# A change to a kernel

A Trainium2 kernel in Tile for eight cores. Each change is traced through the code before it is run; then its result is given, and at the end why.

## The inputs

From the reference program:

~~~python
kernel_name = 'mk_adaln_d1_jaxref_r8_4522d5'
~~~

The reference program's inputs, by name, type and shape, before any split over the cores:

~~~text
L0_attn_x: bfloat16 [4, 512, 128]
L0_attn_Wq: bfloat16 [128, 128]
L0_attn_bq: bfloat16 [128]
L0_attn_Wk: bfloat16 [128, 128]
L0_attn_bk: bfloat16 [128]
L0_attn_Wv: bfloat16 [128, 128]
L0_attn_bv: bfloat16 [128]
L0_attn_Wo: bfloat16 [128, 128]
L0_attn_bo: bfloat16 [128]
L0_attn_gamma: bfloat16 [128]
L0_attn_beta: bfloat16 [128]
L0_ffn_gate_w: bfloat16 [128, 8]
L0_ffn_gate_b: bfloat16 [8]
L0_ffn_w1: bfloat16 [8, 128, 512]
L0_ffn_b1: bfloat16 [8, 512]
L0_ffn_w2: bfloat16 [8, 512, 128]
L0_ffn_b2: bfloat16 [8, 128]
L0_ffn_ln_g: bfloat16 [128]
L0_ffn_ln_b: bfloat16 [128]
L0_c: bfloat16 [4, 128]
L0_wmod: bfloat16 [128, 768]
~~~

## The kernel

This version passes the check below.

~~~python
import numpy as np
import ml_dtypes
from concourse import mybir
import concourse.bass as bass
import concourse.tile as tile
F = mybir.ActivationFunctionType
A = mybir.AluOpType
ET = mybir.EngineType
BF = mybir.dt.bfloat16
F32 = mybir.dt.float32
GROUPS = [list(range(8))]
EPS = 1e-5
TEMP = 0.9
SCALE = 1.0 / float(np.sqrt(8.0))
NEG = -1.0e37
def input_shard_spec():
    return {
        "L0_attn_x": (("core_a", "core_b"), None, None),
        "L0_c": (("core_a", "core_b"), None),
    }
def _consts():
    p = np.arange(128)
    ident = np.eye(128)
    ones_v = np.zeros((128, 4, 32))
    for v in range(4):
        ones_v[:, v, 8 * v : 8 * v + 8] = 1.0
    qmask = np.zeros((128, 4))
    for v in range(4):
        qmask[:, v] = (p // 8) % 4 == v
    ind = np.zeros((128, 4, 128))
    for c in range(4):
        ind[c, c] = ind[32 + c, c] = 1.0
    return np.concatenate([ident, qmask, ones_v.reshape(128, 128), ind.reshape(128, 512)], axis=1)
def _masks():
    p = np.arange(128)
    kc, kp = p // 64, p % 64
    q = np.arange(64)
    return np.stack([np.where(2 * kp[:, None] + kc[:, None] <= 2 * q[None, :] + par, 0.0, NEG) for par in range(2)])
def kernel(tc, ins, outs):
    nc = tc.nc
    x, out = ins["L0_attn_x"], outs[0]
    w1, w2 = ins["L0_ffn_w1"], ins["L0_ffn_w2"]
    P = 128
    cst_np = _consts().astype(ml_dtypes.bfloat16)
    NCST = cst_np.shape[1]
    cst_d = nc.inline_tensor(cst_np, name="cst")
    msk_d = nc.inline_tensor(_masks().astype(ml_dtypes.bfloat16), name="msk")
    idf_d = nc.inline_tensor(np.eye(128, dtype=np.float32), name="idf")
    with (
        tc.sbuf_pool(name="c", bufs=1) as cp,
        tc.sbuf_pool(name="wk", bufs=2) as wk,
        tc.sbuf_pool(name="big", bufs=3) as bp,
        tc.psum_pool(name="ps", bufs=1) as pp,
        tc.manual_schedule(engines={ET.PE, ET.Activation, ET.DVE, ET.Pool, ET.SP}),
    ):
        def ps_S():
            return pp.tile([P, 1024], F32, name="S", tag="S", bufs=2)
        def ps_m(shape, dt=F32, name="m"):
            return pp.tile(shape, dt, name=name, tag="m", bufs=2)
        def sb(shape, dt, name):
            return cp.tile(shape, dt, name=name)
        fin = [sb([P, 128], BF, f"fin{t}") for t in range(2)]
        every = [sb([P, 8, 128], BF, f"every{t}") for t in range(2)]
        xa = sb([P, 2, 256], BF, "xa")
        cst = sb([P, NCST], BF, "cst")
        ccol = sb([P, 1], BF, "ccol")
        bq = sb([P, 1], F32, "bq")
        mask = sb([P, 64], BF, "mask")
        wq, wkk, wv, wo = (sb([P, 128], BF, n) for n in ("wq", "wkk", "wv", "wo"))
        wmod = sb([P, 768], BF, "wmod")
        bv = sb([P, 128], BF, "bv")
        rows = sb([P, 4, 128], BF, "rows")
        bo = sb([1, 128], BF, "bo")
        gwf = sb([P, 8], F32, "gwf")
        gbr = sb([P, 8], F32, "gbr")
        b1t = sb([36, 4, 128], BF, "b1t")
        b2 = sb([8, 128], BF, "b2")
        w1s = sb([P, 8, 512], BF, "w1s")
        w2s = sb([P, 8, 4, 128], BF, "w2s")
        idf = sb([P, 128], F32, "idf")
        xo = sb([P, 2, 128], BF, "xo")
        def rowb(name):
            return ins[name][:].partition_broadcast(P)
        def colv(ap):
            return ap.rearrange("(p o) -> p o", o=1)
        nc.scalar.preload_act_table_set("natural_log_exp_and_others")
        nc.sync.dma_start(out=xa[:], in_=x[0].rearrange("(h p c) d -> p h (c d)", h=2, c=2))
        nc.scalar.dma_start(out=ccol[:], in_=colv(ins["L0_c"][0, :]))
        nc.scalar.dma_start(out=wmod[:], in_=ins["L0_wmod"][:, :])
        nc.scalar.dma_start(out=cst[:, 0:260], in_=cst_d[:, 0:260])
        pid_sp = nc.sync.partition_id()
        par_sp = pid_sp % 2
        nc.sync.dma_start(out=mask[:].unsqueeze(1), in_=msk_d.rearrange("r k q -> k r q")[:, bass.ds(par_sp, 1), :])
        nc.gpsimd.dma_start(out=wkk[:], in_=ins["L0_attn_Wk"][:, :])
        nc.gpsimd.dma_start(out=wq[:], in_=ins["L0_attn_Wq"][:, :])
        nc.gpsimd.dma_start(out=bq[:], in_=colv(ins["L0_attn_bq"][:]))
        nc.gpsimd.dma_start(out=wv[:], in_=ins["L0_attn_Wv"][:, :])
        nc.gpsimd.dma_start(out=bv[:], in_=rowb("L0_attn_bv"))
        nc.sync.dma_start(out=rows[:, 0, :], in_=rowb("L0_attn_gamma"))
        nc.sync.dma_start(out=rows[:, 1, :], in_=rowb("L0_attn_beta"))
        xv = x[0].rearrange("(t p r) d -> p t r d", t=2, r=2)
        nc.sync.dma_start(out=xo[:].unsqueeze(2), in_=xv[:, :, bass.ds(par_sp, 1), :])
        nc.sync.dma_start(out=wo[:], in_=ins["L0_attn_Wo"][:, :])
        nc.sync.dma_start(out=bo[:], in_=ins["L0_attn_bo"][:].rearrange("(o d) -> o d", o=1))
        nc.sync.dma_start(out=w1s[:], in_=w1[:, :, :].rearrange("e d f -> d e f"))
        nc.sync.dma_start(out=cst[0:36, 260:], in_=cst_d[0:36, 260:])
        b1v = ins["L0_ffn_b1"][:, :].rearrange("(g h) (c p) -> h c g p", h=2, c=4)
        for hh in range(2):
            nc.sync.dma_start(out=b1t[32 * hh : 32 * hh + 4], in_=b1v[hh])
        nc.sync.dma_start(out=idf[:], in_=idf_d[:, :])
        nc.sync.dma_start(out=b2[:], in_=ins["L0_ffn_b2"][:, :])
        nc.gpsimd.dma_start(out=gwf[:], in_=ins["L0_ffn_gate_w"][:, :])
        nc.gpsimd.dma_start(out=gbr[:], in_=rowb("L0_ffn_gate_b"))
        nc.sync.dma_start(out=rows[:, 2, :], in_=rowb("L0_ffn_ln_g"))
        nc.sync.dma_start(out=rows[:, 3, :], in_=rowb("L0_ffn_ln_b"))
        nc.sync.dma_start(out=w2s[:], in_=w2[:, :, :].rearrange("e (c p) d -> p e c d", c=4))
        ident = cst[:, 0:128]
        qmask = cst[:, 128:132]
        onesv = cst[:, 132:260].rearrange("p (v m) -> p v m", v=4)
        ind = cst[:, 260:772]
        dz = sb([P, 512], BF, "dz")
        nc.vector.memset(dz[:], 0.0)
        epst = sb([P, 1], F32, "epst")
        nc.vector.memset(epst[:], EPS)
        vz = sb([P, 4, 544], BF, "vz")
        nc.vector.memset(vz[:], 0.0)
        ones = sb([1, 128], BF, "ones")
        nc.vector.memset(ones[:], 1.0)
        zt = [sb([P, 128], BF, f"zt{t}") for t in range(2)]
        mhalf = sb([P, 2], F32, "mhalf")
        nc.vector.memset(mhalf[:], -0.5)
        warm = pp.tile([P, 512], F32, name="warm", tag="O", bufs=1)
        def dummy(n):
            for _ in range(n):
                nc.tensor.matmul(warm[:], dz[:, 0:128], dz[:], start=True, stop=True)
        pid_pe = nc.tensor.partition_id()
        par_pe = pid_pe % 2
        dummy(6)
        def ln_stats(src, n, tag):
            st = wk.tile([P, n, 6], F32, name="st" + tag)
            for i in range(n):
                nc.vector.bn_stats(st[:, i, :], src(i))
            return st
        def ln_aggr(st, n, tag):
            mv = wk.tile([P, n, 2], F32, name="mv" + tag)
            for i in range(n):
                nc.vector.bn_aggr(mv[:, i, :], st[:, i, :])
            return mv
        def ln_rows(src, n, tag):
            return ln_aggr(ln_stats(src, n, tag), n, tag)
        def rstd_act(mv, n, tag):
            ln = wk.tile([P, n], F32, name="ln" + tag)
            rs = wk.tile([P, n], F32, name="rs" + tag)
            nc.scalar.activation(ln[:], mv[:, :, 1], F.Ln, bias=epst[:])
            nc.scalar.activation(rs[:], ln[:], F.Exp, scale=-0.5)
            return rs
        def rstd_pool(mv, n, tag):
            rs = wk.tile([P, n], F32, name="rs" + tag)
            ve = wk.tile([P, n], F32, name="ve" + tag)
            nc.vector.tensor_scalar(ve[:], mv[:, :, 1], EPS, None, op0=A.add)
            nc.gpsimd.tensor_tensor(rs[:], ve[:], mhalf[:, 0:n], op=A.pow)
            return rs
        hT = sb([P, 2, 2, 2, 64], BF, "hT")
        kT = sb([P, 2, 2, 128], BF, "kT")
        qT = sb([P, 4, 2, 128], BF, "qT")
        cf = sb([P, 4], F32, "cf")
        silu = sb([P, 1], BF, "silu")
        modc = sb([P, 4], F32, "modc")
        pm = ps_m([P, 4], name="pm")
        sa, ca1, sbc, cb1 = (modc[:, i : i + 1] for i in range(4))
        def xrow(h):
            return lambda i: xa[:, h, 128 * i : 128 * i + 128]
        def z_op(z, h, mv, rs):
            for i in range(2):
                nc.vector.tensor_scalar(z[:, i, :], xrow(h)(i), mv[:, i, 0:1], rs[:, i : i + 1], op0=A.subtract, op1=A.mult)
        nc.scalar.activation(cf[:, 0:1], ccol[:], F.Exp, scale=-1.0)
        mv0 = ln_rows(xrow(0), 2, "a0")
        nc.vector.tensor_scalar(cf[:, 1:2], cf[:, 0:1], 1.0, None, op0=A.add)
        rs0 = rstd_act(mv0, 2, "a0")
        nc.vector.reciprocal(cf[:, 2:3], cf[:, 1:2])
        nc.vector.tensor_tensor(silu[:], ccol[:], cf[:, 2:3], op=A.mult)
        for i, ch in enumerate((0, 1, 3, 4)):
            nc.tensor.matmul(pm[:, i : i + 1], wmod[:, 128 * ch : 128 * ch + 128], silu[:], start=True, stop=True)
        z0 = wk.tile([P, 2, 128], BF, name="z")
        z_op(z0, 0, mv0, rs0)
        nc.vector.tensor_copy(modc[:, 0::2], pm[:, 0::2])
        nc.vector.tensor_scalar(modc[:, 1::2], pm[:, 1::2], 1.0, None, op0=A.add)
        def h_half(h, z):
            pt = ps_m([P, 2, 128], BF, name="pt")
            for i in range(2):
                nc.tensor.transpose(pt[:, i, :], z[:, i, :], ident)
            nc.vector.tensor_scalar(
                hT[:, h].rearrange("d j c i -> d c j i"), pt[:].rearrange("d c (j i) -> d c j i", j=2), ca1, sa, op0=A.mult, op1=A.add
            )
        def fill(ap, k, start=True):
            for i in range(k):
                nc.tensor.matmul(ap, dz[:, 0:128], dz[:, 0 : ap.shape[-1]], start=start and i == 0, stop=True, skip_group_check=True)
        def k_half(h, eng, k=0):
            pk = ps_m([P, 256], name="pk")
            fill(pk[:], k)
            nc.tensor.matmul(pk[:], wkk[:], hT[:, h].rearrange("d j c i -> d (j c i)"), start=True, stop=True)
            if eng == "act":
                nc.scalar.activation(kT[:, h].rearrange("d c p -> d (c p)"), pk[:], F.Copy)
            else:
                nc.vector.tensor_copy(kT[:, h].rearrange("d c p -> d (c p)"), pk[:])
        def q_half(h):
            pq = ps_m([P, 128], name="pq")
            hv = hT[:, h].rearrange("d j c i -> d j (c i)")
            nc.tensor.matmul(pq[:].rearrange("e (j i) -> e j i", j=2), wq[:], hv[:, :, bass.ds(par_pe * 64, 64)], start=True, stop=True)
            nc.vector.scalar_tensor_tensor(
                qT[:, :, h, :],
                pq[:].unsqueeze(1).to_broadcast([P, 4, 128]),
                bq[:],
                qmask.unsqueeze(2).to_broadcast([P, 4, 128]),
                op0=A.add,
                op1=A.mult,
            )
        def v_half(h):
            pv = ps_m([P, 2, 128], name="pv")
            for i in range(2):
                nc.tensor.matmul(pv[:, i, :], hT[:, h, i].rearrange("d c i -> d (c i)"), wv[:], start=True, stop=True)
            for i in range(2):
                dst = vz[:, 2 * h + i, :].rearrange("p (v x) -> p v x", x=136)[:, :, 0:128].rearrange("p v (g m) -> p v g m", g=4)[:, :, :, 0:8]
                nc.vector.tensor_tensor(
                    dst,
                    pv[:, i, :].rearrange("p (g v d) -> p v g d", g=4, v=4),
                    bv[:].rearrange("p (g v d) -> p v g d", g=4, v=4),
                    op=A.add,
                )
        vzm = vz[:, :, 0:512].rearrange("p j (v g m) -> p j v g m", v=4, g=4)
        h_half(0, z0)
        dummy(1)
        st1 = ln_stats(xrow(1), 2, "a1")
        k_half(0, "act")
        q_half(0)
        steps = [(t, j, gp) for t in range(2) for j in range(2 + 2 * t) for gp in range(2)]
        S_of, P_of, O_of = {}, {}, {}
        def width(t, j):
            return 64 if j == 2 * t + 1 else 128
        def alloc_S(n):
            t, j, gp = steps[n]
            w = width(t, j)
            diag = j >= 2 * t
            S = ps_S()
            if w == 128:
                Sv = S[:].rearrange("k (g v q) -> k g v q", g=2, v=4)
            else:
                Sv = S[:].rearrange("k (g x) -> k g x", g=2)[:, :, 0:256].rearrange("k g (v q) -> k g v q", v=4)
            if diag:
                for g2 in range(2):
                    nc.tensor.matmul(
                        Sv[:, g2, :, 0:64], ident, mask[:].unsqueeze(1).to_broadcast([P, 4, 64]), start=True, stop=False, skip_group_check=True
                    )
            S_of[n] = Sv
        def emit_S(n):
            t, j, gp = steps[n]
            w = width(t, j)
            q0 = 128 - w
            diag = j >= 2 * t
            if n not in S_of:
                alloc_S(n)
            Sv = S_of[n]
            for g2 in range(2):
                g = 2 * gp + g2
                lh = kT[32 * g : 32 * g + 32, j // 2, j % 2, :]
                nc.tensor.matmul(Sv[:, g2], lh, qT[32 * g : 32 * g + 32, :, t, q0:], start=not diag, stop=True, skip_group_check=True)
        def emit_exp(n):
            t, j, gp = steps[n]
            w = width(t, j)
            pT = bp.tile([P, 2, 4, w], BF, name="pT", tag=f"pT{w}", bufs=4)
            nc.scalar.activation(pT[:], S_of.pop(n), F.Exp, scale=SCALE)
            P_of[n] = pT
        def emit_PV(t, j, n, k):
            w = width(t, j)
            q0 = 128 - w
            if j == 0:
                O_of[t] = (
                    pp.tile([P, 128], F32, name="po", tag="O", bufs=1),
                    pp.tile([P, 512], F32, name="psm", tag="Sm", bufs=1),
                )
            po, psm = O_of[t]
            pts = [P_of.pop(n - 1), P_of.pop(n)]
            fill(psm[:, 128:512], k, j == 0)
            last = j == 2 * t + 1
            for v in range(4):
                st = j == 0 and v == 0
                en = last and v == 3
                for g in range(4):
                    nc.tensor.matmul(
                        po[32 * g : 32 * g + 32, q0:], vzm[:, j, v, g, :], pts[g // 2][:, g % 2, v, :], start=st, stop=en, skip_group_check=True
                    )
                for g in range(4):
                    nc.tensor.matmul(
                        psm[32 * g : 32 * g + 32, q0:128], onesv[:, v, :], pts[g // 2][:, g % 2, v, :], start=st, stop=en, skip_group_check=True
                    )
        G1 = sb([P, 128], F32, "G1")
        B1 = sb([P, 128], F32, "B1")
        G3 = sb([P, 128], F32, "G3")
        B3 = sb([P, 128], F32, "B3")
        xb = sb([P, 2, 128], F32, "xb")
        x1 = sb([P, 2, 128], F32, "x1")
        x1b = sb([P, 2, 128], F32, "x1b")
        pg = sb([P, 2, 8], F32, "pg")
        pgT = sb([8, 2, 128], BF, "pgT")
        acc = [sb([P, 128], F32, f"acc{t}") for t in range(2)]
        sg = sb([P, 2, 128], F32, "sg")
        gg = sb([P, 2, 128], F32, "gg")
        gr = sb([P, 2, 128], F32, "gr")
        silub = sb([P, 128], BF, "silub")
        silo = sb([P, 128], BF, "silo")
        def mod_rows_a():
            nc.gpsimd.tensor_tensor(cf[:, 3:4], ccol[:], cf[:, 2:3], op=A.mult)
            nc.gpsimd.tensor_copy(silub[:], cf[:, 3:4].to_broadcast([P, 128]))
            nc.gpsimd.tensor_tensor(silo[:], cf[:, 3:4].to_broadcast([P, 128]), silub[:], op=A.subtract)
        def mod_rows_b():
            pr = ps_m([P, 2, 128], name="pr")
            for i, ch in enumerate((2, 5)):
                nc.tensor.matmul(pr[:, i, :], silub[:], wmod[:, 128 * ch : 128 * ch + 128], start=True, stop=False)
                nc.tensor.matmul(pr[:, i, :], silo[:], wmod[:, 128 * ch : 128 * ch + 128], start=False, stop=True)
            nc.vector.tensor_copy(gr[:], pr[:])
        def clamp(i):
            g, s_, o = gr[:, i, :], sg[:, i, :], gg[:, i, :]
            nc.gpsimd.tensor_scalar(s_, g, 0.0, 2.0, op0=A.is_ge, op1=A.mult)
            nc.gpsimd.tensor_scalar(s_, s_, 1.0, None, op0=A.subtract)
            nc.gpsimd.tensor_tensor(o, g, s_, op=A.mult)
            nc.gpsimd.tensor_scalar(o, o, 0.25, None, op0=A.max)
            nc.gpsimd.tensor_tensor(o, o, s_, op=A.mult)
        def mod_rows_c():
            clamp(0)
            nc.gpsimd.tensor_tensor(G1[:], gg[:, 0, :], rows[:, 0, :], op=A.mult)
            nc.gpsimd.tensor_tensor(B1[:], gg[:, 0, :], rows[:, 1, :], op=A.mult)
            for t in range(2):
                nc.gpsimd.tensor_tensor(xb[:, t, :], xo[:, t, :], B1[:], op=A.add)
        def mod_rows_d():
            clamp(1)
            nc.gpsimd.tensor_tensor(G3[:], gg[:, 1, :], rows[:, 2, :], op=A.mult)
            nc.gpsimd.tensor_tensor(B3[:], gg[:, 1, :], rows[:, 3, :], op=A.mult)
        rr = [sb([P, 128], F32, f"rr{t}") for t in range(2)]
        py_of, oT_of = {}, {}
        def norm(t, hi):
            po, psm = O_of[t]
            if not hi:
                oT_of[t] = wk.tile([P, 128], BF, name="oT")
            c0, c1 = (64, 128) if hi else (0, 64)
            nc.vector.reciprocal(rr[t][:, c0:c1], psm[:, c0:c1])
            nc.vector.tensor_tensor(oT_of[t][:, c0:c1], po[:, c0:c1], rr[t][:, c0:c1], op=A.mult)
        def post(t):
            norm(t, True)
            py = ps_m([P, 128], name="py")
            nc.tensor.matmul(py[:], ones[:], bo[:], start=True, stop=False)
            yield
            nc.tensor.matmul(py[:], oT_of[t][:], wo[:], start=False, stop=True)
            yield
            mv = ln_rows(lambda i: py[:], 1, "y")
            rs = rstd_pool(mv, 1, "y")
            ty = wk.tile([P, 128], F32, name="ty")
            nc.vector.scalar_tensor_tensor(ty[:], py[:], mv[:, 0, 0:1], G1[:], op0=A.subtract, op1=A.mult)
            yield
            nc.vector.scalar_tensor_tensor(x1[:, t, :], ty[:], rs[:], xb[:, t, :], op0=A.mult, op1=A.add)
            mv = ln_rows(lambda i: x1[:, t, :], 1, "x")
            rs = rstd_pool(mv, 1, "x")
            yield
            z2 = wk.tile([P, 128], F32, name="z2")
            nc.vector.tensor_scalar(z2[:], x1[:, t, :], mv[:, 0, 0:1], rs[:], op0=A.subtract, op1=A.mult)
            yield
            pz = ps_m([P, 128], name="pz")
            nc.tensor.transpose(pz[:], z2[:], idf[:])
            yield
            nc.vector.tensor_scalar(zt[t][:], pz[:], cb1, sbc, op0=A.mult, op1=A.add)
            h2 = wk.tile([P, 128], F32, name="h2")
            nc.vector.tensor_scalar(h2[:], pz[:], cb1, sbc, op0=A.mult, op1=A.add)
            yield
            pl = ps_m([P, 8], name="pl")
            nc.tensor.matmul(pl[:], h2[:], gwf[:], start=True, stop=True)
            yield
            lg = wk.tile([P, 8], F32, name="lg")
            nc.vector.tensor_tensor(lg[:], pl[:], gbr[:], op=A.add)
            top = wk.tile([P, 8], F32, name="top")
            nc.vector.max(top[:], lg[:])
            nb = wk.tile([P, 1], F32, name="nb")
            th = wk.tile([P, 8], F32, name="th")
            nc.vector.tensor_scalar(nb[:], top[:, 0:1], top[:, 1:2], -0.5 / TEMP, op0=A.add, op1=A.mult)
            yield
            nc.scalar.activation(th[:], lg[:], F.Tanh, bias=nb[:], scale=1.0 / TEMP)
            yield
            nc.vector.tensor_scalar(th[:], th[:], 0.5, 0.5, op0=A.mult, op1=A.add)
            nc.vector.scalar_tensor_tensor(pg[:, t, :], lg[:], top[:, 1:2], th[:], op0=A.is_ge, op1=A.mult)
            ppg = ps_m([8, 128], name="ppg")
            nc.tensor.transpose(ppg[:], pg[:, t, :], idf[:])
            yield
            nc.vector.tensor_copy(pgT[:, t, :], ppg[:])
            pb = ps_m([P, 128], name="pb")
            nc.tensor.matmul(pb[:], pgT[:, t, :], b2[:], start=True, stop=True)
            yield
            nc.vector.tensor_tensor(acc[t][:], pb[:], acc[t][:], op=A.add)
        H_of, G_of, Y_of = {}, {}, {}
        def ffn1(t, ep):
            S = ps_S()
            Sv = S[:].rearrange("f (e c q) -> f e c q", e=2, c=4)
            for e2 in range(2):
                r0 = 32 * e2
                nc.tensor.matmul(
                    Sv[:, e2].rearrange("f c q -> f (c q)"), b1t[r0 : r0 + 4, ep, :], ind[r0 : r0 + 4, :], start=True, stop=False, skip_group_check=True
                )
            for e2 in range(2):
                e = 2 * ep + e2
                for c in range(4):
                    nc.tensor.matmul(
                        Sv[:, e2, c, :], w1s[:, e, 128 * c : 128 * c + 128], zt[t][:], start=False, stop=True, skip_group_check=True
                    )
            H_of[t, ep] = Sv
        def gelu(t, ep):
            G = bp.tile([P, 2, 4, 128], BF, name="G", tag="G", bufs=3)
            Sv = H_of.pop((t, ep))
            if (t, ep) == (1, 3):
                for e2 in range(2):
                    nc.scalar.activation(G[:, e2], Sv[:, e2], F.Gelu)
            else:
                nc.scalar.activation(G[:], Sv, F.Gelu)
            G_of[t, ep] = G
        def ffn2(t, ep):
            G = G_of.pop((t, ep))
            pf = pp.tile([P, 2, 128], F32, name="pf", tag=("O", "Sm")[ep % 2], bufs=1)
            for e2 in range(2):
                e = 2 * ep + e2
                for c in range(4):
                    nc.tensor.matmul(pf[:, e2, :], G[:, e2, c, :], w2s[:, e, c, :], start=c == 0, stop=c == 3)
            Y_of[t, ep] = pf
        def combine(t, ep):
            pf = Y_of.pop((t, ep))
            for e2 in range(2):
                e = 2 * ep + e2
                if e == 0:
                    nc.vector.tensor_scalar(acc[t][:], pf[:, e2, :], pg[:, t, e : e + 1], None, op0=A.mult)
                else:
                    nc.vector.scalar_tensor_tensor(acc[t][:], pf[:, e2, :], pg[:, t, e : e + 1], acc[t][:], op0=A.mult, op1=A.add)
        def finish(t):
            mv = ln_rows(lambda i: acc[t][:], 1, "f")
            rs = rstd_pool(mv, 1, "f")
            tf = wk.tile([P, 128], F32, name="tf")
            nc.vector.scalar_tensor_tensor(tf[:], acc[t][:], mv[:, 0, 0:1], G3[:], op0=A.subtract, op1=A.mult)
            nc.vector.scalar_tensor_tensor(fin[t][:], tf[:], rs[:], x1b[:, t, :], op0=A.mult, op1=A.add)
        ov = out[:, :, :].rearrange("b (t p r) d -> t p b (r d)", t=2, r=2)
        def gather(t):
            with tc.collective(replica_groups=GROUPS, shared_outs=[every[t][:]], sems=1, stream=t) as cc:
                cc.remote_dma_broadcast_einops(every[t][:], fin[t][:], remote_sem=cc.sems[0], repeat="R p f -> S p R f")
                cc.wait_inc(cc.sems[0], 16, acquire=[every[t][:]])
            nc.sync.dma_start(out=ov[t], in_=every[t][:].rearrange("p (b r) d -> p b (r d)", b=4))
        gens = {}
        def adv(t, k=1):
            if t not in gens:
                gens[t] = post(t)
            for _ in range(k):
                next(gens[t], None)
        def x1b_op(t):
            nc.gpsimd.tensor_tensor(x1b[:, t, :], x1[:, t, :], B3[:], op=A.add)
        def hook(n):
            if n == 0:
                h_half(1, z1)
            elif n == 1:
                mod_rows_b()
            elif n == 2:
                norm(0, False)
                k_half(1, "dve")
            elif n == 3:
                mod_rows_c()
            elif n == 4:
                adv(0)
                v_half(1)
            elif n == 5:
                adv(0)
                adv(0)
            elif n == 6:
                adv(0)
            elif n == 7:
                adv(0)
                mod_rows_d()
            elif n == 8:
                adv(0)
                adv(0)
            elif n == 9:
                adv(0)
                norm(1, False)
            elif n == 10:
                ffn1(0, 0)
            elif n == 11:
                adv(1)
                adv(0)
        mv1 = ln_aggr(st1, 2, "a1")
        mod_rows_a()
        rs1 = rstd_pool(mv1, 2, "a1")
        alloc_S(0)
        v_half(0)
        emit_S(0)
        alloc_S(1)
        emit_S(1)
        dummy(1)
        z1 = wk.tile([P, 2, 128], BF, name="z")
        z_op(z1, 1, mv1, rs1)
        FILL = {1: 3, 3: 3, 5: 1, 7: 1, 9: 1, 11: 0}
        for n, (t, j, gp) in enumerate(steps):
            emit_exp(n)
            if n + 2 < len(steps):
                emit_S(n + 2)
            if n == 1:
                q_half(1)
            if gp == 1:
                emit_PV(t, j, n, FILL[n])
            hook(n)
        nc.scalar.preload_act_table_set("gelu_and_others")
        ffn1(0, 1)
        adv(1)
        adv(1)
        x1b_op(0)
        gelu(0, 0)
        adv(0)
        ffn1(0, 2)
        ffn2(0, 0)
        adv(0)
        adv(1)
        gelu(0, 1)
        ffn1(0, 3)
        combine(0, 0)
        ffn2(0, 1)
        adv(1)
        adv(1)
        adv(0)
        adv(1)
        combine(0, 1)
        gelu(0, 2)
        ffn1(1, 0)
        ffn2(0, 2)
        adv(1)
        adv(0)
        combine(0, 2)
        gelu(0, 3)
        ffn1(1, 1)
        adv(1)
        ffn2(0, 3)
        combine(0, 3)
        gelu(1, 0)
        adv(1)
        ffn1(1, 2)
        ffn2(1, 0)
        adv(1)
        finish(0)
        x1b_op(1)
        gelu(1, 1)
        combine(1, 0)
        ffn1(1, 3)
        ffn2(1, 1)
        gather(0)
        adv(1)
        gelu(1, 2)
        combine(1, 1)
        ffn2(1, 2)
        adv(1)
        gelu(1, 3)
        combine(1, 2)
        ffn2(1, 3)
        combine(1, 3)
        finish(1)
        gather(1)
~~~

## The check

Each version is built for the chip and then run in the instruction-level simulator with its race detector on. The run must end, and the outputs must be finite and agree with the reference within bounds. A version can fail by a data race, a semaphore race, a deadlock, NaN or inf, wrong values, a read of memory that it has not written, or a refusal by the build. The simulator fills memory that was never written with NaN and refuses most reads of bytes that still belong to an earlier tile. Tile gives a tile its slot at its first write; tiles of one tag take their slots in the order in which the code first writes them, while other ready work may be reordered; a deadlock over slots is found when the kernel is built. The race detector takes semaphore waits and drains, with what follows from them, as order. Queue order serves between TensorE's matmuls and transposes, except in the row-tile case below; on another engine it does not order a compute instruction's write after an earlier compute instruction's read, whatever the distance. It also counts as data races, when nothing orders them, two engines on one PSUM bank and 32-partition quadrant, reads included; two matmuls from different row tiles of one tiling mode into one bank and quadrant; and two Pool instructions in which different Q7 cores both read or both write the same 16 partitions, the cores being counted from each operand's start partition. A wait on an engine's compute instruction covers its earlier compute instructions. Most reads of SBUF or PSUM bytes last written under another tensor's name are refused, padding included.

## Change 1, to the kernel above

~~~diff
--- before.py
+++ after.py
@@ -27,10 +27,10 @@
     qmask = np.zeros((128, 4))
     for v in range(4):
         qmask[:, v] = (p // 8) % 4 == v
-    ind = np.zeros((128, 4, 128))
-    for c in range(4):
-        ind[c, c] = ind[32 + c, c] = 1.0
-    return np.concatenate([ident, qmask, ones_v.reshape(128, 128), ind.reshape(128, 512)], axis=1)
+    center = np.eye(128)
+    center[:, 127] = 0.0
+    center[127, :127] = -1.0
+    return np.concatenate([ident, qmask, ones_v.reshape(128, 128), center], axis=1)
 def _masks():
     p = np.arange(128)
     kc, kp = p // 64, p % 64
@@ -73,7 +73,7 @@
         bo = sb([1, 128], BF, "bo")
         gwf = sb([P, 8], F32, "gwf")
         gbr = sb([P, 8], F32, "gbr")
-        b1t = sb([36, 4, 128], BF, "b1t")
+        b1z = sb([P, 8, 512], BF, "b1z")
         b2 = sb([8, 128], BF, "b2")
         w1s = sb([P, 8, 512], BF, "w1s")
         w2s = sb([P, 8, 4, 128], BF, "w2s")
@@ -87,7 +87,7 @@
         nc.sync.dma_start(out=xa[:], in_=x[0].rearrange("(h p c) d -> p h (c d)", h=2, c=2))
         nc.scalar.dma_start(out=ccol[:], in_=colv(ins["L0_c"][0, :]))
         nc.scalar.dma_start(out=wmod[:], in_=ins["L0_wmod"][:, :])
-        nc.scalar.dma_start(out=cst[:, 0:260], in_=cst_d[:, 0:260])
+        nc.scalar.dma_start(out=cst[:], in_=cst_d[:, :])
         pid_sp = nc.sync.partition_id()
         par_sp = pid_sp % 2
         nc.sync.dma_start(out=mask[:].unsqueeze(1), in_=msk_d.rearrange("r k q -> k r q")[:, bass.ds(par_sp, 1), :])
@@ -96,17 +96,17 @@
         nc.gpsimd.dma_start(out=bq[:], in_=colv(ins["L0_attn_bq"][:]))
         nc.gpsimd.dma_start(out=wv[:], in_=ins["L0_attn_Wv"][:, :])
         nc.gpsimd.dma_start(out=bv[:], in_=rowb("L0_attn_bv"))
-        nc.sync.dma_start(out=rows[:, 0, :], in_=rowb("L0_attn_gamma"))
-        nc.sync.dma_start(out=rows[:, 1, :], in_=rowb("L0_attn_beta"))
-        xv = x[0].rearrange("(t p r) d -> p t r d", t=2, r=2)
-        nc.sync.dma_start(out=xo[:].unsqueeze(2), in_=xv[:, :, bass.ds(par_sp, 1), :])
-        nc.sync.dma_start(out=wo[:], in_=ins["L0_attn_Wo"][:, :])
-        nc.sync.dma_start(out=bo[:], in_=ins["L0_attn_bo"][:].rearrange("(o d) -> o d", o=1))
-        nc.sync.dma_start(out=w1s[:], in_=w1[:, :, :].rearrange("e d f -> d e f"))
-        nc.sync.dma_start(out=cst[0:36, 260:], in_=cst_d[0:36, 260:])
-        b1v = ins["L0_ffn_b1"][:, :].rearrange("(g h) (c p) -> h c g p", h=2, c=4)
-        for hh in range(2):
-            nc.sync.dma_start(out=b1t[32 * hh : 32 * hh + 4], in_=b1v[hh])
+        for i in range(4):
+            nc.sync.dma_start(out=w1s[:, 2 * i : 2 * i + 2], in_=w1[2 * i : 2 * i + 2].rearrange("e d f -> d e f"))
+            if i == 0:
+                nc.sync.dma_start(out=b1z[127:128], in_=ins["L0_ffn_b1"][:, :].rearrange("(o e) f -> o e f", o=1))
+            if i == 1:
+                nc.sync.dma_start(out=rows[:, 0, :], in_=rowb("L0_attn_gamma"))
+                nc.sync.dma_start(out=rows[:, 1, :], in_=rowb("L0_attn_beta"))
+                xv = x[0].rearrange("(t p r) d -> p t r d", t=2, r=2)
+                nc.sync.dma_start(out=xo[:].unsqueeze(2), in_=xv[:, :, bass.ds(par_sp, 1), :])
+                nc.sync.dma_start(out=wo[:], in_=ins["L0_attn_Wo"][:, :])
+                nc.sync.dma_start(out=bo[:], in_=ins["L0_attn_bo"][:].rearrange("(o d) -> o d", o=1))
         nc.sync.dma_start(out=idf[:], in_=idf_d[:, :])
         nc.sync.dma_start(out=b2[:], in_=ins["L0_ffn_b2"][:, :])
         nc.gpsimd.dma_start(out=gwf[:], in_=ins["L0_ffn_gate_w"][:, :])
@@ -117,7 +117,7 @@
         ident = cst[:, 0:128]
         qmask = cst[:, 128:132]
         onesv = cst[:, 132:260].rearrange("p (v m) -> p v m", v=4)
-        ind = cst[:, 260:772]
+        center = cst[:, 260:388]
         dz = sb([P, 512], BF, "dz")
         nc.vector.memset(dz[:], 0.0)
         epst = sb([P, 1], F32, "epst")
@@ -127,6 +127,8 @@
         ones = sb([1, 128], BF, "ones")
         nc.vector.memset(ones[:], 1.0)
         zt = [sb([P, 128], BF, f"zt{t}") for t in range(2)]
+        for t in range(2):
+            nc.vector.memset(zt[t][:], 1.0)
         mhalf = sb([P, 2], F32, "mhalf")
         nc.vector.memset(mhalf[:], -0.5)
         warm = pp.tile([P, 512], F32, name="warm", tag="O", bufs=1)
@@ -173,6 +175,12 @@
         def z_op(z, h, mv, rs):
             for i in range(2):
                 nc.vector.tensor_scalar(z[:, i, :], xrow(h)(i), mv[:, i, 0:1], rs[:, i : i + 1], op0=A.subtract, op1=A.mult)
+        Am = sb([P, 128], BF, "Am")
+        w1c = sb([P, 8, 512], BF, "w1c")
+        def prep_w1(e):
+            pw = ps_m([P, 512], name="pw")
+            nc.tensor.matmul(pw[:], Am[:], w1s[:, e, :], start=True, stop=True)
+            nc.vector.tensor_tensor(w1c[:, e, :], pw[:], b1z[:, e, :], op=A.add)
         nc.scalar.activation(cf[:, 0:1], ccol[:], F.Exp, scale=-1.0)
         mv0 = ln_rows(xrow(0), 2, "a0")
         nc.vector.tensor_scalar(cf[:, 1:2], cf[:, 0:1], 1.0, None, op0=A.add)
@@ -228,9 +236,14 @@
                     op=A.add,
                 )
         vzm = vz[:, :, 0:512].rearrange("p j (v g m) -> p j v g m", v=4, g=4)
+        st1 = wk.tile([P, 2, 6], F32, name="sta1")
+        nc.vector.bn_stats(st1[:, 0, :], xrow(1)(0))
         h_half(0, z0)
         dummy(1)
-        st1 = ln_stats(xrow(1), 2, "a1")
+        nc.scalar.activation(Am[:, 0:127], center[:, 0:127], F.Copy, scale=cb1)
+        nc.scalar.activation(Am[:, 127:128], sbc, F.Copy)
+        nc.vector.bn_stats(st1[:, 1, :], xrow(1)(1))
+        mv1 = ln_aggr(st1, 2, "a1")
         k_half(0, "act")
         q_half(0)
         steps = [(t, j, gp) for t in range(2) for j in range(2 + 2 * t) for gp in range(2)]
@@ -346,9 +359,9 @@
             nc.vector.tensor_tensor(oT_of[t][:, c0:c1], po[:, c0:c1], rr[t][:, c0:c1], op=A.mult)
         def post(t):
             norm(t, True)
+            yield
             py = ps_m([P, 128], name="py")
             nc.tensor.matmul(py[:], ones[:], bo[:], start=True, stop=False)
-            yield
             nc.tensor.matmul(py[:], oT_of[t][:], wo[:], start=False, stop=True)
             yield
             mv = ln_rows(lambda i: py[:], 1, "y")
@@ -366,7 +379,7 @@
             pz = ps_m([P, 128], name="pz")
             nc.tensor.transpose(pz[:], z2[:], idf[:])
             yield
-            nc.vector.tensor_scalar(zt[t][:], pz[:], cb1, sbc, op0=A.mult, op1=A.add)
+            nc.vector.tensor_copy(zt[t][0:127, :], pz[0:127, :])
             h2 = wk.tile([P, 128], F32, name="h2")
             nc.vector.tensor_scalar(h2[:], pz[:], cb1, sbc, op0=A.mult, op1=A.add)
             yield
@@ -398,16 +411,9 @@
             S = ps_S()
             Sv = S[:].rearrange("f (e c q) -> f e c q", e=2, c=4)
             for e2 in range(2):
-                r0 = 32 * e2
-                nc.tensor.matmul(
-                    Sv[:, e2].rearrange("f c q -> f (c q)"), b1t[r0 : r0 + 4, ep, :], ind[r0 : r0 + 4, :], start=True, stop=False, skip_group_check=True
-                )
-            for e2 in range(2):
                 e = 2 * ep + e2
                 for c in range(4):
-                    nc.tensor.matmul(
-                        Sv[:, e2, c, :], w1s[:, e, 128 * c : 128 * c + 128], zt[t][:], start=False, stop=True, skip_group_check=True
-                    )
+                    nc.tensor.matmul(Sv[:, e2, c, :], w1c[:, e, 128 * c : 128 * c + 128], zt[t][:], start=True, stop=True)
             H_of[t, ep] = Sv
         def gelu(t, ep):
             G = bp.tile([P, 2, 4, 128], BF, name="G", tag="G", bufs=3)
@@ -458,37 +464,48 @@
             if n == 0:
                 h_half(1, z1)
             elif n == 1:
+                prep_w1(0)
+            elif n == 2:
                 mod_rows_b()
-            elif n == 2:
                 norm(0, False)
+                prep_w1(1)
+            elif n == 3:
                 k_half(1, "dve")
-            elif n == 3:
                 mod_rows_c()
             elif n == 4:
                 adv(0)
                 v_half(1)
+                prep_w1(2)
             elif n == 5:
                 adv(0)
                 adv(0)
+                prep_w1(3)
             elif n == 6:
                 adv(0)
+                prep_w1(4)
             elif n == 7:
                 adv(0)
                 mod_rows_d()
+                prep_w1(5)
             elif n == 8:
                 adv(0)
                 adv(0)
             elif n == 9:
-                adv(0)
                 norm(1, False)
+                prep_w1(6)
+                adv(0)
             elif n == 10:
                 ffn1(0, 0)
             elif n == 11:
                 adv(1)
                 adv(0)
-        mv1 = ln_aggr(st1, 2, "a1")
+                prep_w1(7)
+        ve1 = wk.tile([P, 2], F32, name="ve1")
+        rs1 = wk.tile([P, 2], F32, name="rs1")
+        nc.gpsimd.tensor_scalar(ve1[:], mv1[:, :, 1], EPS, None, op0=A.add)
+        nc.gpsimd.tensor_tensor(rs1[:], ve1[:], mhalf[:], op=A.pow)
         mod_rows_a()
-        rs1 = rstd_pool(mv1, 2, "a1")
+        nc.gpsimd.memset(b1z[0:127], 0.0)
         alloc_S(0)
         v_half(0)
         emit_S(0)
@@ -497,7 +514,7 @@
         dummy(1)
         z1 = wk.tile([P, 2, 128], BF, name="z")
         z_op(z1, 1, mv1, rs1)
-        FILL = {1: 3, 3: 3, 5: 1, 7: 1, 9: 1, 11: 0}
+        FILL = {1: 1, 3: 1, 5: 0, 7: 0, 9: 0, 11: 0}
         for n, (t, j, gp) in enumerate(steps):
             emit_exp(n)
             if n + 2 < len(steps):
~~~

### Trace

1. Hunks in order.
 - `_consts`: `ind` (512 columns) becomes `center` (128 columns), so NCST goes from 772 to 388.
 - SBUF: `b1t` is replaced by `b1z` [128,8,512] bf16. `Am` and `w1c` [128,8,512] are added.
 - DMAs: `cst` is loaded whole on the scalar queue. `w1s` comes in four pieces. `b1z[127:128]` is loaded, and `rows`, `xo`, `wo` and `bo` move between the pieces.
 - `zt[t]` is set to 1.0, and later only `zt[t][0:127]` is overwritten.
 - `prep_w1(e)`: a tag "m" tile `pw` [128,512] F32, one matmul, one DVE add.
 - `st1`/`mv1` are computed earlier, and two ScalarE copies build `Am`.
 - `post`: the first yield moves ahead of `py`.
 - `ffn1`: the bias matmuls go, and each matmul has start=True.
 - Hooks: reordered, with eight `prep_w1` calls. `rs1` is computed on Pool, which also sets `b1z[0:127]` to zero. FILL shrinks.

2. Is the algebra right? `nc.tensor.matmul(pw[:], Am[:], w1s[:, e, :])` gives pw[m,f] = sum_k Am[k,m]·w1[k,f].
 - For m<127, Am[k,m] = center[k,m]·cb1[k], so pw[m] = cb1[m]·w1[m] − cb1[127]·w1[127].
 - Column 127 is `sbc`, so pw[127] = sum_k sbc[k]·w1[k]. `b1z` adds b1 on row 127 only.
 - `zt` holds z[0..126] and 1.0. The result is sum_{m<127} z[m]·cb1[m]·w1[m] − cb1[127]·w1[127]·sum_{m<127} z[m] + sbc·w1 + b1.
 - z2 is mean-subtracted over its 128 features, so −sum_{m<127} z[m] = z[127]. This equals h·w1 + b1.
 - The assignment `center[:, 127] = 0.0` makes element (127,127) 0, `center[127, :127] = -1.0` does not reach it, and column 127 of Am is written separately. The identity holds.

3. Is the rounding tolerable? `zt`, `Am` and `w1c` are bf16. The implied z[127] carries the summed rounding of 127 entries, about sqrt(127) times one entry's error. The plain product already sums as many independent errors, so the FFN input error grows by a factor near 1.4, plus a rounding of `Am` and `w1c`. The gate still uses fp32 `h2`, so expert choice is unchanged. Only an unprinted bound could object.

4. Who writes each new operand before it is read?
 - `cst[:]` is loaded before use, and `center = cst[:, 260:388]` lies inside 388 columns.
 - `Am[:, 0:127]` and `Am[:, 127:128]` cover all 128 columns. `cb1` and `sbc` come from the two `modc` writes, which stand before `h_half(0, z0)`.
 - `b1z`: the Pool memset covers partitions 0–126 and the DMA covers 127. Both stand before hook 1, and they share no bytes.
 - `zt`: the full memset, then 0:127 in step 7 of `post`. Partition 127 stays 1.0.
 - `w1c`: experts 0 and 1 are built at hooks 1 and 2, 2 to 5 at hooks 4 to 7, 6 at hook 9 and 7 at hook 11. `ffn1(0,0)` stands at hook 10 and needs 0 and 1. `ffn1(0,3)` comes after the loop and needs 6 and 7. All are written first.

5. Are the operands legal?
 - `w1[2 * i : 2 * i + 2]` gives [128,2,512], matching the `w1s` slice. `(o e) f -> o e f` gives [1,8,512], matching `b1z[127:128]`. The removed code fed b1 to a bf16 tile on the same queue, so no cast appears.
 - `F.Copy` with `scale=cb1` uses a per-partition SBUF pointer, which the Trainium skill's ScalarE activation table page says works whichever table is read. Copy is filler in every set.
 - The DVE add reads one PSUM tensor and one SBUF tensor, within the limit of one PSUM input in the skill's PSUM page.
 - The new Pool lines touch only SBUF (`mv1`, `ve1`, `mhalf`, `rs1`, `b1z`), every operand starting at partition 0, so the cores split alike.

6. PSUM space: S takes 2×2 banks, O one, Sm one, m two, eight in all. `pw` is 2 KiB, exactly one bank, so m does not grow. SBUF grows by about 15 KiB against named tiles well below the limit.

7. Can tag "m" with two slots lock up now that `pw` tiles fall between held tiles? Order of first writes:
 - Hook 0 pt; n=1 pq, pw0; hook 2 pr, pw1; hook 3 pk; hook 4 pv, pw2. Each is read out within its own call.
 - Hook 5: `adv(0)` writes py, the next `adv(0)` reads it last at `ty`, then pw3. With the old yield place, py would have been held across pv and pw2; the moved yield prevents that.
 - Hook 6 pw4; hook 7 pw5; hook 8 pz, with both reads in the second adv.
 - Hook 9: pw6 first, then pl. Hook 11: `adv(0)` reads pl into `lg`, then pw7.
 - Tail: py1, then ppg0, pz1, pb0, pl1, ppg1, pb1. ppg0 is read by `pgT` just before pb0, pz1 by step 7 before pl1, and pb0 by the following `adv(0)`. Never does a new tile need a slot whose last reader stands later.

8. Do moved hooks break an attention order?
 - `k_half(1)` is now at hook 3; j=2 is first used by `emit_S(8)` at n=6. `q_half(1)` at n=1 follows `h_half(1, z1)` at hook 0 and is first used by `emit_S(4)` at n=2. `v_half(1)` is at hook 4, and its first PV is at n=9.
 - `norm(0, True)` runs at hook 4, before `emit_PV(1,0,5)` takes O and Sm again.
 - `gr` is written at hook 2, and `mod_rows_c` reads it at hook 3. G1 and xb exist before hooks 5 and 6.

9. Does FILL=0 leave psm's written-bits unset? At n=5 no fill runs. The first sums matmul of each g has `st` true with q0=0, writes 128 columns of its own quadrant and clears that quadrant's bits. `po` has never had a fill. Only columns 0:128 are read. The missing fill matters to nothing that is read.

10. Do `ffn1`'s four start=True matmuls per bank destroy each other? Each group is one matmul over its own 128 columns. By the skill's PSUM page a start clears bits, not data, so earlier columns survive and nothing accumulates later. The old bias matmuls at rows 0 and 32 are gone, so no row-tile pair arises here.

11. Does the earlier `mv1` or the Pool path miss an order? `mv1` is written on DVE before `k_half(0)`; Pool reads it into `ve1`, then into `rs1`, and `z_op(z1...)` reads `rs1` afterwards. These are ordinary tile dependencies, whose semaphores are generated. `mod_rows_a` and the memset follow on Pool without reading later work, so no cycle forms.

12. Weighing: no certain fault was found. The riskiest new access is `prep_w1`'s read of the whole `b1z`, and `nc.gpsimd.memset(b1z[0:127], 0.0)` together with the row-127 DMA closes it. The slot order of "m" is closed by the moved yield in `post`. What remains is the bf16 rounding of the folded weights. The forecast is a pass.

Verdict before the run: it passes the check (chance of passing: 86 in 100).

### Result

The version passed the check.

## Why change 1 passed

A near version deadlocked:

~~~text
concourse.bass_interp.DeadlockException: Deadlock detected!
Tile pw_656 (needed by I-657, InstMatmult from kernel.py::182) is waiting for a slot of tag 'm' of pool 'ps' (bufs=2); all of that tag's slots are held by pl_605, py_654.
If the tiles on a line above must be live at the same time, raise bufs= for their tag or give some of them another tag.
Core 0, ins I-658, InstTensorTensor from kernel.py::183 deadlocked waiting for instruction I-657, InstMatmult from kernel.py::182 to complete in instruction I-658
Core 0, ins I-660, InstTensorTensor from kernel.py::390 deadlocked waiting for instruction I-658, InstTensorTensor from kernel.py::183 to start in instruction I-660
[cut]
~~~

From that version to this one:

~~~diff
--- before.py
+++ after.py
@@ -360,7 +360,7 @@
         def post(t):
             norm(t, True)
+            yield
             py = ps_m([P, 128], name="py")
             nc.tensor.matmul(py[:], ones[:], bo[:], start=True, stop=False)
-            yield
             nc.tensor.matmul(py[:], oT_of[t][:], wo[:], start=False, stop=True)
             yield
@@ -499,6 +499,6 @@
             elif n == 11:
                 adv(1)
+                adv(0)
                 prep_w1(7)
-                adv(0)
         ve1 = wk.tile([P, 2], F32, name="ve1")
         rs1 = wk.tile([P, 2], F32, name="rs1")
~~~

Tag "m" has two slots, and `prep_w1` puts one-bank `pw` tiles among tiles that wait for later readers. The riskiest place is hook 11. Hook 9 wrote `pl`, which is read only by the next `adv(0)`, in `nc.vector.tensor_tensor(lg[:], pl[:], gbr[:], op=A.add)`.

Here `adv(1)` stops after `norm(1, True)` because the `yield` stands ahead of `py`. `adv(0)` reads `pl`, and `prep_w1(7)` follows.

In the near version the same `adv(1)` wrote `py` for its bias matmul, and `prep_w1(7)` stood before `adv(0)`. The message names `pl_605` and `py_654` as the holders and `pw_656` as the waiter. The DVE add I-658 waits for I-657. I-660, likely the `lg` add that frees `pl`, is stuck behind I-658. The other holder's last reader, the `ty` line, stands in a later `adv(1)`.

By slot count either edit breaks this cycle: without `py`, only `pl` is held; with `adv(0)` first, `pl` is freed. Neither alone was run. The rule comes from the message: with `bufs=2`, a third tile cannot be placed while both slots await readers behind it. In this version each later "m" tile finds a slot whose readers stand earlier in the code.

On a chip. No chip run of this version is shown, and a pass in the simulator leaves that open.

The trace in hindsight. The forecast was right. Step 7 decided it: it follows the first writes of tag "m" and puts the `lg` read of `pl` ahead of `pw7`. 

Step 7 credits the moved yield at hook 4, and the last step credits it without naming a hook. At hook 4 the old place was harmless: one slot held `py`, the other passed from `pv` to `pw2`. The place it matters is hook 11, beside the reordered `adv(0)`, which the trace lists without naming as a guard.

The pass settles the rounding doubt of step 3 for this check's unprinted bounds. No step rested on left-out lines.

To carry over. When a change adds tiles to a two-slot tag inside hand-interleaved generator steps, list at each hook the tiles whose last reader has not yet been issued. Where `tc.manual_schedule` fixes an engine's order, a new tile's write or read must not stand on that engine ahead of the reader that would free its slot.
